# A change to a kernel

A Trainium2 kernel in raw Bass. Each change is traced through the code before it is run; then its result is given, and at the end why.

## The inputs

From the reference program:

~~~python
kernel_name = 'mk_metaformer_d1_conv_nchw128_r2_27ddea'
_drawn_inputs = setup_inputs
def setup_inputs(seed: int=0):
    np.random.seed(seed)
    _w = jnp.asarray
    def _rec_inputs():
        import jax
        import jax.numpy as jnp
        _gk = jax.random.key(seed)
        x = -7.109e-05 + 0.9999 * jax.random.normal(jax.random.fold_in(_gk, 1), (8, 64, 128, 128), jnp.float32)
        return x
    x = _rec_inputs()
    def _L0_conv_setup():
        import jax, jax.numpy as jnp
        import numpy as np
        C = 64
        GROUPS = 8
        EPS = 1e-05
        key = jax.random.key(seed)
        ks = jax.random.split(key, 7)
        x = jax.random.normal(ks[0], (8, C, 128, 128), dtype=jnp.float32)
        gn_w = jax.random.normal(ks[1], (C,), dtype=jnp.float32) * 0.02 + 1.0
        gn_b = jax.random.normal(ks[2], (C,), dtype=jnp.float32) * 0.02
        w1 = jax.random.normal(ks[3], (C, C), dtype=jnp.float32) * (1.0 / np.sqrt(C))
        b1 = jax.random.normal(ks[4], (C,), dtype=jnp.float32) * 0.02
        w2 = jax.random.normal(ks[5], (C, C), dtype=jnp.float32) * (1.0 / np.sqrt(C))
        b2 = jax.random.normal(ks[6], (C,), dtype=jnp.float32) * 0.02
        return {'x': x, 'gn_w': gn_w, 'gn_b': gn_b, 'w1': w1, 'b1': b1, 'w2': w2, 'b2': b2}
    _L0_conv_all = _L0_conv_setup()
    _L0_conv_in = {k: v for k, v in _L0_conv_all.items() if k in ('gn_w', 'gn_b', 'w1', 'b1', 'w2', 'b2')}
    del _L0_conv_all
    def _L0_ffn_setup():
        import jax, jax.numpy as jnp
        import numpy as np
        B, S, D, E, H, O, K = (256, 1024, 64, 32, 256, 64, 8)
        key = jax.random.key(seed)
        k0, k1, k2, k3 = jax.random.split(key, 4)
        x = jax.random.normal(k0, (B, S, D), dtype=jnp.float32)
        gate_w = jax.random.normal(k1, (E, D), dtype=jnp.float32) * (1.0 / np.sqrt(D))
        gate_b = jnp.zeros((E,), dtype=jnp.float32)
        weight1 = jax.random.uniform(k2, (E, D + 1, H), dtype=jnp.float32, minval=-1.0, maxval=1.0) * (1.0 / np.sqrt(D + 1))
        weight2 = jax.random.uniform(k3, (E, H + 1, O), dtype=jnp.float32, minval=-1.0, maxval=1.0) * (1.0 / np.sqrt(H + 1))
        return {'x': x, 'gate_w': gate_w, 'gate_b': gate_b, 'weight1': weight1, 'weight2': weight2}
    _L0_ffn_all = _L0_ffn_setup()
    _L0_ffn_in = {k: v for k, v in _L0_ffn_all.items() if k in ('gate_w', 'gate_b', 'weight1', 'weight2')}
    del _L0_ffn_all
    return {'x': x, 'L0_conv_gn_w': _L0_conv_in['gn_w'], 'L0_conv_gn_b': _L0_conv_in['gn_b'], 'L0_conv_w1': _L0_conv_in['w1'], 'L0_conv_b1': _L0_conv_in['b1'], 'L0_conv_w2': _L0_conv_in['w2'], 'L0_conv_b2': _L0_conv_in['b2'], 'L0_ffn_gate_w': _L0_ffn_in['gate_w'], 'L0_ffn_gate_b': _L0_ffn_in['gate_b'], 'L0_ffn_weight1': _L0_ffn_in['weight1'], 'L0_ffn_weight2': _L0_ffn_in['weight2']}
def setup_inputs(seed=0):
    import zlib
    import numpy as np
    out = dict(_drawn_inputs(seed))
    spreads = {'L0_ffn_gate_b': (0.0, 0.8)}
    factors = {'L0_conv_gn_w': 7.238,
     'L0_conv_gn_b': 8.0,
     'L0_conv_b1': 21.524,
     'L0_conv_b2': 5.331,
     'L0_ffn_gate_w': 8.0,
     'L0_ffn_weight1': 8.0,
     'L0_ffn_weight2': 8.0}
    for name, (base, spread) in spreads.items():
        noise = np.random.default_rng([zlib.crc32(name.encode()), seed]).standard_normal(out[name].shape)
        drawn = base * np.exp(spread * noise) if base else spread * noise
        out[name] = jnp.asarray(drawn.astype(out[name].dtype))
    for name, factor in factors.items():
        out[name] = (out[name] * factor).astype(out[name].dtype)
    return out
~~~

## The kernel

This version passes the check below. Parts that the changes do not touch are left out, as marked.

~~~python
from contextlib import ExitStack
import concourse.bass as bass
from concourse import mybir
F32 = mybir.dt.float32
F32R = mybir.dt.float32r
U32 = mybir.dt.uint32
ALU = mybir.AluOpType
ACT = mybir.ActivationFunctionType
AX = mybir.AxisListType
P = 128
C = 64
HALVES = 2
NB = 8
PIX = 128 * 128
HW = PIX // HALVES
CH = 512
SUB = 256
UN = 2 * CH
NU = HW // UN
NCH = 2 * NU
NG = NU // 2
NE = 32
K = 8
HID = 256
EPS_C = 1e-6
EPS = 1e-5
GN_GROUP = 8
GATHERS = K * NE // P
# ... lines 29 to 31 left out
PIECES = 4
PIECE = HW // 2 // PIECES
# ... lines 34 to 59 stand in the diff
    order = [jobs_of(it)[at] for at in sorted(jobs_of(it))]
    return before + order.index((kind, k)) + 1
def mk_metaformer_kernel(nc, x, gn_w, gn_b, w1T, b1, w2T, b2, gateT, gate_b, e_w1, e_w2, *outs):
    ctx = ExitStack()
    with ctx:
        def sb(name, shape, dt=F32):
            return ctx.enter_context(nc.sbuf_tensor(name, shape, dt))
        def banks(name, n=1):
            return ctx.enter_context(nc.psum_tensor(name, [P, n * CH], F32))
        def sem(name):
            return ctx.enter_context(nc.semaphore(name))
        xs = [sb(f"xs{i}", [P, HW]) for i in range(2)]
# ... lines 72 to 78 stand in the diff
        ident = sb("ident", [P, P])
        stat_w = sb("stat_w", [P, 8, 32])
        spread = sb("spread", [P, 16 * 64], F32R)
        second = sb("second", [P, 1])
        gsel = sb("gsel", [P, P])
        w1bd = sb("w1bd", [P, P])
# ... lines 85 to 87 left out
        gbd = sb("gbd", [P, C])
# ... lines 89 to 91 left out
        kmask = sb("kmask", [P, 4])
        esel = sb("esel", [P, NE])
# ... lines 94 to 102 left out
        gsq = sb("gsq", [P, NU])
        gs = sb("gs", [P, 2])
# ... lines 105 to 114 stand in the diff
        fpos = sb("fpos", [P, K], U32)
        mine = sb("mine", [P, 2 * GATHERS, 4])
        pick = sb("pick", [P, 2 * GATHERS])
        onehot = junk[:, 0:2 * GATHERS * 4 * CAND].bitcast(F32).rearrange("p (f r k) -> p f r k", f=GATHERS, r=4)
        gbm = sb("gbm", [P, 4])
        tval = sb("tval", [P, GATHERS])
        dexp = sb("dexp", [P, 4, PIECES])
        djunk = sb("djunk", [P, 4, PIECES])
# ... lines 123 to 146 left out
        bc, cv = banks("bc", 2), banks("cv", 2)
        pt, lgp, st1, st2 = banks("pt"), banks("lgp"), banks("st1"), banks("st2")
        bc_of = [bc[:, 0:CH], bc[:, CH:2 * CH]]
# ... lines 150 to 155 stand in the diff
        sumx_done, mean_ready, mean_steps = sem("sumx_done"), sem("mean_ready"), sem("mean_steps")
        bc_filled, bc_used = sem("bc_filled"), sem("bc_used")
        sqc_done, sumsq_done = sem("sqc_done"), sem("sumsq_done")
        lnv_done, y0_ready, rstd_steps, rstd_ready = (sem(n) for n in ("lnv_done", "y0_ready", "rstd_steps", "rstd_ready"))
        usq_done, s_done = sem("usq_done"), sem("s_done")
        gn_steps, gnred_ready, gnps_done, gnv_ready = (sem(n) for n in ("gn_steps", "gnred_ready", "gnps_done", "gnv_ready"))
        gnln_done, gny_ready, gnbias_ready, w1n_ready = (sem(n) for n in ("gnln_done", "gny_ready", "gnbias_ready", "w1n_ready"))
        c_done, h_done, d_done, x1_done = (sem(n) for n in ("c_done", "h_done", "d_done", "x1_done"))
        e_done, lcopy_done, t_done, tok_done = (sem(n) for n in ("e_done", "lcopy_done", "t_done", "tok_done"))
        sqx_done, grp_done = sem("sqx_done"), sem("grp_done")
# ... lines 166 to 172 stand in the diff
        zero_ready, ht_ready = sem("zero_ready"), sem("ht_ready")
        t2_done = sem("t2_done")
        ln_steps, rvar_ready, rln_done, ry_ready = (sem(n) for n in ("ln_steps", "rvar_ready", "rln_done", "ry_ready"))
        z_ready, pool_done, pooled_ready = (sem(n) for n in ("z_ready", "pool_done", "pooled_ready"))
        ew_in, l1_done, gelu_done, l2_done = (sem(n) for n in ("ew_in", "l1_done", "gelu_done", "l2_done"))
        eo_ready, ob_done, diag_ready = (sem(n) for n in ("eo_ready", "ob_done", "diag_ready"))
        pxr_done, eq_ready, z_done, add_done, row_ready = (
            sem(n) for n in ("pxr_done", "eq_ready", "z_done", "add_done", "row_ready"))
# ... lines 181 to 188 stand in the diff
        def half_chunk(buf, u, h, sl):
            return buf[C * h:C * h + C, UN * u + CH * sl:UN * u + CH * sl + CH]
        bc_l = bc[:].rearrange("p (sl i r) -> p i sl r", sl=2, i=2)
        def place(b, i):
            return PIECE * ((PIECES * b + i) % RING)
        def piece(b, i):
            return lg[:, place(b, i):place(b, i) + PIECE]
        def used(eng, it, kind, k):
            eng.wait_ge(bc_used, job_count(it, kind, k))
        def wait(eng, s, value):
            if value > 0:
                eng.wait_ge(s, value)
        class Steps:
            def __init__(self, eng, s, base):
                self.eng, self.sem, self.base, self.n = eng, s, base, 0
            def __call__(self, ins):
                self.n += 1
                ins.then_inc(self.sem, 1)
                self.eng.wait_ge(self.sem, self.base + self.n)
# ... lines 208 to 212 left out
        def _(sp):
            def load(b, m, slot):
                for h in range(HALVES):
                    sp.dma_start(xs[slot][C * h:C * h + C, 2 * UN * m:2 * UN * (m + 1)], x_h[b, h, :, m, :]).then_inc(x_in[m], 16)
# ... lines 217 to 229 left out
            sp.wait_ge(sumx_done, 1)
            for m in range(NG):
                load(1, m, 1)
            def load_weights(part):
                e = slice(NE // 4 * part, NE // 4 * (part + 1))
                if part == 0:
                    sp.wait_ge(grp_done, 7 * NG)
                    sp.dma_start(eb2, e_w2[:, HID, :]).then_inc(ew_in, 16)
# ... lines 238 to 275 stand in the diff
                for sub in range(2):
                    for w in range(2):
                        for sl in range(2):
                            c, q, col = 2 * w + sl, 2 * m + sub, UN * ((2 * m + w) % ring) + CH * sl + SUB * sub
                            mm = pe.matmul(dst[32 * c:32 * c + 32], stat_w[:, q, :], src[:, col:col + SUB],
                                           start=first and m == 0 and sub == 0, stop=True, skip_group_check=True)
                return mm
            def conv1(b, par, u):
# ... lines 284 to 290 left out
                mm.then_inc(c_done, 1)
            def conv2(b, u):
                pe.wait_ge(h_done, NU * b + u + 1)
                for sl, h in ((0, 0), (1, 1), (0, 1), (1, 0)):
                    r = slice(C * sl, C * sl + C)
                    mm = pe.matmul(cv[C * h:C * h + C, CH * sl:CH * sl + CH], w2bd[r, r], hid[r, CH * h:CH * h + CH],
                                   start=True, stop=True)
                mm.then_inc(d_done, 1)
# ... lines 299 to 307 stand in the diff
                wait(pe, lcopy_done, NU * b + u)
                for sl in range(2):
                    for sub in range(2):
                        for h in range(2):
                            c, col = 2 * sub + h, UN * u + CH * sl + SUB * sub
# ... lines 313 to 315 left out
            def x1_sums(b, par, m):
                if m == 0:
                    wait(pe, var2_ready, b)
                pe.wait_ge(x1_done, NU * b + 2 * m + 2)
                sum_group(st2[:, 0:SUB], xs[par], m, NU, True)
            def x1_square_sums(b, m):
                pe.wait_ge(sqx_done, NU * b + 2 * m + 2)
                sum_group(st2[:, SUB:2 * SUB], sqx, m, 2, False).then_inc(grp_done, 1)
            def x_sums(n, m):
                if m == 0:
                    wait(pe, rstd_ready, n)
                pe.wait_ge(x_in[m], 32 * (n + 1))
                mm = sum_group(st1[:, 0:SUB], xs[n % 2], m, NU, True)
                if m == NG - 1:
                    mm.then_inc(sumx_done, 1)
# ... lines 331 to 333 left out
            def spread_stat(it, at):
# ... lines 335 to 344 left out
                if kind == "S" and k == 0:
                    pe.wait_ge(rstd_ready, n + 1)
# ... lines 347 to 352 stand in the diff
                            u = L_UNITS[k] + 2 * i
                            c, w = 2 * (u % 2) + sl, 4 * C * (u // 2)
                            weights, stat = spread[32 * c:32 * c + 32, w:w + 4 * C:2], rstd2_s
                        else:
                            c, w = 2 * (k % 2) + sl, 2 * C * (2 * (k // 2) + i)
                            weights, stat = spread[32 * c:32 * c + 32, w:w + 2 * C], mean_s if kind == "C" else rstd_s
# ... lines 359 to 373 stand in the diff
                    if p2 and s >= 2 and s % 2 == 0:
                        x1_sums(b, par, s // 2 - 1)
                    if p1:
                        for m in SUMSQ_AT.get((s, 0), ()):
                            xc_square_sums(n, m)
                    spread_stat(it, (s, 1))
                    if p2 and not p1 and s in PAIR_AT:
# ... lines 381 to 387 stand in the diff
                        for m in SUMSQ_AT.get((s, 1), ()):
                            xc_square_sums(n, m)
# ... lines 390 to 415 stand in the diff
                        mm = pe.matmul(pc[0:C, NE * b:NE * b + NE], zs[:, b, g, :], esel[:],
                                       start=(g == 0), stop=(g == GATHERS - 1))
                mm.then_inc(pool_done, 1)
            def spread_pixels(p):
                pe.wait_ge(diag_ready, p + 1)
                wait(pe, eq_ready, p - 1)
                pe.matmul(bc_of[p % 2], ones[:], diags[p], start=True, stop=True).then_inc(pxr_done, 1)
            pe.wait_ge(const_v, 1)
            for m in range(NG):
                x_sums(0, m)
            iteration(-1, 1, True, False)
# ... lines 427 to 434 stand in the diff
            pe.wait_ge(tok_done, NCH * NB)
            for h in range(HALVES):
                mm = pe.matmul(pt[C * h:C * h + C, 0:NE], eb2, ident[0:NE, 0:NE], start=True, stop=True)
            mm.then_inc(pex_done, 1)
            pe.wait_ge(z_ready, 1)
            pe.wait_ge(x1_done, NU * NB)
            pool_rows(0, 6)
            spread_pixels(3)
            pe.wait_ge(z_ready, 2)
            pool_rows(6, NB)
            pe.wait_ge(pooled_ready, 1)
            for e in range(NE):
                grp, slot = e // 4, e % 4
                mm = pe.matmul(h_banks[grp // 2][32 * slot:32 * slot + 32, HID * (grp % 2):HID * (grp % 2) + HID],
                               pool_f[:, NB * e:NB * e + 32], ew1[:, e, :], start=True, stop=True, skip_group_check=True)
                if e % 8 == 7:
                    mm.then_inc(l1_done, 1)
# ... lines 452 to 489 left out
        def _(act):
            def rsqrt_start(v, ln, y, eps, ln_done, y_ready, count):
                nc.scalar.activation(ln, v, ACT.Ln, bias=eps).then_inc(ln_done, 1)
                act.wait_ge(ln_done, count)
                nc.scalar.activation(y, ln, ACT.Exp, scale=-0.5).then_inc(y_ready, 1)
# ... lines 495 to 498 left out
            def relu(b, par, u):
                act.wait_ge(c_done, NU * b + u + 1)
                wait(act, d_done, NU * b + u)
                if u == 0:
                    act.wait_ge(w1n_ready, 2 * (b + 1))
                nc.scalar.activation(hid[:], cv[:], ACT.Relu, bias=b1n[:, par:par + 1]).then_inc(h_done, 1)
# ... lines 505 to 512 stand in the diff
                i = PIECES * b + u // 2
                if i >= RING:
                    act.wait_ge(expl_done, i - RING + 1)
                col = place(b, u // 2) + CH * (u % 2)
                nc.scalar.activation(lg[:, col:col + CH], lgp[:], ACT.Copy).then_inc(lcopy_done, 1)
            def square_x1(b, par, u):
                act.wait_ge(x1_done, NU * b + u + 1)
                wait(act, grp_done, NG * b + u // 2)
                nc.scalar.activation(unit(sqx, u, 2), unit(xs[par], u), ACT.Square).then_inc(sqx_done, 1)
            def square_stat(it, at):
                if at not in jobs_of(it):
                    return
                kind, k = jobs_of(it)[at]
# ... lines 526 to 532 stand in the diff
                    wait(act, usq_done, NU * n + k)
                    if k == 0:
                        wait(act, gnred_ready, 2 * n)
                        wait(act, idx_ready, it - 1)
                    nc.scalar.activation(junk[:], unit(us[n % 2], k), ACT.Square, accum_out=gsq[:, k:k + 1]).then_inc(usq_done, 1)
            def explog(t, i):
                act.wait_ge(top_ready, PIECES * t + i + 1)
                nc.scalar.activation(piece(t, i), piece(t, i), ACT.Exp, bias=nmax[:, i:i + 1],
                                     accum_out=cnd[:, 2 * CAND + i:2 * CAND + i + 1]).then_inc(expl_done, 1)
            def ln2_mean_square(t):
                act.wait_ge(grp_done, NG * (t + 1))
                nc.scalar.activation(ta[:], st2[:, 0:SUB], ACT.Square).then_inc(msq_done, 1)
            def ln2_rsqrt(t):
                act.wait_ge(var2_ready, t + 1)
                rsqrt_start(v2[:], ta[:], y2[:], 0.0, ln2_done, y2_ready, t + 1)
# ... lines 548 to 605 stand in the diff
            token_rsqrt(1, 6, NB)
            nc.scalar.preload_act_table_set("gelu_and_others")
            for i in range(4):
                act.wait_ge(l1_done, i + 1)
                nc.scalar.activation(hg[:, CH * i:CH * i + CH], h_banks[i][:], ACT.Gelu).then_inc(gelu_done, 1)
        @block.vector
        def _(dve):
            def use_spread(it, at):
                if at not in jobs_of(it):
                    return
# ... lines 616 to 622 stand in the diff
                    lt = lt.rearrange("p (i w sl r) -> p w i sl r", i=2, w=2, sl=2)[:, u % 2]
                    ins = nc.vector.tensor_tensor(lt, lt, bc_l, ALU.mult)
                elif kind == "C":
                    ins = nc.vector.tensor_tensor(unit(us[n % 2], k), unit(xs[n % 2], k), bc[:], ALU.subtract)
# ... lines 627 to 630 left out
            def x1(b, par, u):
                dve.wait_ge(d_done, NU * b + u + 1)
                dve.wait_ge(s_done, NU * b + u + 1)
                xu = unit(xs[par], u)
                nc.vector.scalar_tensor_tensor(out=xu, in0=cv[:], scalar=vecs[:, 3:4], in1=xu,
                                               op0=ALU.add, op1=ALU.add).then_inc(x1_done, 1)
            def mean(n):
                link = Steps(dve, mean_steps, MEAN_STEPS * n)
                dve.wait_ge(sumx_done, n + 1)
                link(nc.vector.tensor_copy(hi[:], st1[:, 0:SUB]))
                nc.vector.scalar_tensor_tensor(out=mean_s[:], in0=hi[:].bitcast(F32), scalar=second[:], in1=st1[:, 0:SUB],
                                               op0=ALU.mult, op1=ALU.add).then_inc(mean_ready, 1)
# ... lines 643 to 674 left out
            def ln2_variance(t, link):
                dve.wait_ge(msq_done, t + 1)
                link(nc.vector.scalar_tensor_tensor(out=v2[:], in0=st2[:, SUB:2 * SUB], scalar=EPS, in1=ta[:],
                                                    op0=ALU.add, op1=ALU.subtract))
                nc.vector.tensor_scalar(v2[:], v2[:], EPS, None, ALU.max).then_inc(var2_ready, 1)
            def ln2_rstd(t, link):
# ... lines 681 to 683 left out
                link(nc.vector.tensor_copy(hi[:], tb[:]))
                nc.vector.scalar_tensor_tensor(out=rstd2_s[:], in0=hi[:].bitcast(F32), scalar=second[:], in1=tb[:],
# ... lines 686 to 713 stand in the diff
                link(nc.vector.tensor_reduce(pick[:], mine[:], AX.X, ALU.add))
                nc.vector.tensor_tensor(gbm[:, 1:2], gate_bias[:], gbm[:, 0:1], ALU.subtract).then_inc(bias_ready, 1)
                for f in range(GATHERS):
                    ins = nc.vector.scalar_tensor_tensor(out=onehot[:, f], in0=iota[:], scalar=pick[:, GATHERS + f:GATHERS + f + 1],
                                                         in1=cpix, op0=ALU.is_equal, op1=ALU.mult)
                link(ins)
# ... lines 720 to 774 stand in the diff
                shape = [P, n1 - n0, C]
                r = rows_all.rearrange("p b g c -> p (b g) c")[:, n0:n1]
                zz = zs.rearrange("p b g c -> p (b g) c")[:, n0:n1]
                q = zsq[part][:, 0:(n1 - n0) * C].rearrange("p (n c) -> p n c", c=C)
                mean, var, y, a, rs, ws = (tr[:, i, n0:n1] for i in range(6))
# ... lines 780 to 821 left out
            dve.wait_ge(const_p, 1)
            for q in range(4):
# ... lines 824 to 826 left out
                cs(nc.vector.tensor_reduce(tb[r, 16:17], up, AX.X, ALU.add))
            nc.vector.tensor_copy(spread[:].rearrange("p (r y) -> p r y", y=C), tb[:, 0:16].unsqueeze(2).broadcast_to([P, 16, C]))
# ... lines 829 to 834 stand in the diff
            cs(ins)
            nc.vector.tensor_tensor(cen[:], ident[:], cen[:], ALU.subtract).then_inc(const_v, 1)
            dve.wait_ge(const_v, 2)
            iteration(-1, 1, True, False)
# ... lines 839 to 855 stand in the diff
            token_norm(1, 6, NB)
            dve.wait_ge(zero_ready, 1)
            dve.wait_ge(pool_done, 2)
            nc.vector.tensor_copy(pool_f[0:C, 0:NE * NB].rearrange("c (e b) -> c b e", b=NB),
                                  pc[0:C, 0:NE * NB].rearrange("c (b e) -> c b e", b=NB)).then_inc(pooled_ready, 1)
# ... lines 861 to 891 left out
        def _(pool):
# ... lines 893 to 898 left out
            for h in range(HALVES):
# ... lines 900 to 904 left out
                ins = nc.gpsimd.affine_select(out=v, in_=v, compare_op=ALU.is_ge, fill=0.0, base=GN_GROUP - 1, pattern=pat,
                                              channel_multiplier=-1)
# ... lines 907 to 913 stand in the diff
                        rows_all[:, b, g, :], None, outs[b],
                        bass.IndirectOffsetOnAxis(ap=idx_all[:, b, g:g + 1], axis=0)).then_inc(rows_in[b >= 6], 16)
            def add(n, k):
# ... lines 917 to 949 left out
    ins = {
        "x": np.ascontiguousarray(x).reshape(NB, C, PIX),
        "gn_w": L0_conv_gn_w, "gn_b": L0_conv_gn_b,
        "w1T": np.asarray(L0_conv_w1).T, "b1": L0_conv_b1,
        "w2T": np.asarray(L0_conv_w2).T, "b2": L0_conv_b2,
        "gateT": np.asarray(L0_ffn_gate_w).T, "gate_b": L0_ffn_gate_b,
# ... lines 956 to 965 left out
        args.append(nc.dram_tensor(name, (PIX, C), F32, kind="ExternalOutput").ap())
# ... lines 967 to 970 left out
~~~

## The check

Each version is built for the chip and then run in the instruction-level simulator with its race detector on. The run must end, and the outputs must be finite and agree with the reference within bounds. A version can fail by a data race, a semaphore race, a deadlock, NaN or inf, wrong values, a read of memory that it has not written, or a refusal by the build. The simulator fills memory that was never written with NaN and refuses most reads of bytes that still belong to an earlier tile.

## Change 1, to the kernel above

~~~diff
--- before.py
+++ after.py
@@ -34,26 +34,30 @@
 RING = 6
 CAND = PIECES * K
 MRG = 2 * CAND + PIECES
-SQC = 4
-L_JOBS = {(1, 1): 0, (1, 2): 1, (4, 0): 2, (4, 1): 3}
-C_JOBS = {(2, 0): 0, (2, 1): 1, (2, 2): 2, (2, 3): 3, (3, 0): 4, (3, 1): 5, (3, 2): 6, (3, 3): 7}
-S_JOBS = {(4, 3): 0, (5, 0): 1, (5, 1): 2, (5, 2): 3, (6, 0): 4, (6, 1): 5, (6, 2): 6, (7, 0): 7}
+SQC = 3
+L_JOBS = {(1, 1): 0, (1, 2): 1, (4, 1): 2, (4, 2): 3}
+C_JOBS = {(1, 3): 0, (2, 0): 1, (2, 1): 2, (2, 2): 3, (3, 0): 4, (3, 1): 5, (3, 2): 6, (4, 0): 7}
+S_JOBS = {(5, 1): 0, (5, 2): 1, (5, 3): 2, (6, 0): 3, (6, 1): 4, (6, 2): 5, (7, 0): 6, (7, 1): 7}
 LAST_L_JOBS = {(1, 1): 0, (1, 2): 1, (2, 0): 2, (2, 1): 3}
-SPOTS = 4
-SUMSQ_AT = {(2, 1): (0,), (3, 0): (1,), (3, 1): (2,), (4, 0): (3,)}
+M_JOB, LAST_M_JOB = (2, 3), (5, 3)
+SUMSQ_AT = {(2, 1): (0,), (3, 0): (1,), (4, 0): (2,), (4, 1): (3,)}
 L_UNITS = (0, 1, 4, 5)
-TOP_AT = {4: 0, 5: 1, 6: 2}
-LAST_TOP_AT = {2: 0, 3: 1, 4: 2, 5: 3}
+TOP_AT = {3: 0, 5: 1, 6: 2}
+LAST_TOP_AT = {1: 0, 2: 1, 3: 2, 4: 3}
 LATE_ADDS = (6, 7)
-PAIR_AT, NORM_AT = (4, 5, 6), (3, 4, 5)
+PAIR_AT, NORM_AT = (5, 6, 7), (5, 6, 7)
 def jobs_of(it):
-    p1, tl = it + 1 < NB, 1 <= it <= NB
+    p1, tl, m = it + 1 < NB, 1 <= it <= NB, it - 2
     jobs = {}
     if p1:
         jobs.update({at: ("C", k) for at, k in C_JOBS.items()})
         jobs.update({at: ("S", k) for at, k in S_JOBS.items()})
     if tl:
         jobs.update({at: ("L", k) for at, k in (L_JOBS if p1 else LAST_L_JOBS).items()})
+    if 0 <= m < NB - 2:
+        jobs[M_JOB] = ("M", m)
+    if it >= NB - 1:
+        jobs[LAST_M_JOB] = ("M", it - 1)
     return jobs
 def job_count(it, kind, k):
     before = sum(len(jobs_of(i)) for i in range(-1, it))
@@ -72,7 +76,7 @@
         us = [sb(f"us{i}", [P, HW]) for i in range(2)]
         lg = sb("lg", [P, RING * PIECE])
         hid = sb("hid", [P, UN])
-        tok = [sb(f"tok{i}", [P, HALVES, 4, C]) for i in range(2)]
+        tok = [sb(f"tok{i}", [P, HALVES, 8, C]) for i in range(2)]
         sqc = sb("sqc", [P, SQC * UN])
         sqx = sb("sqx", [P, 2 * UN])
         junk = sb("junk", [P, UN], mybir.dt.bfloat16)
@@ -105,10 +109,13 @@
         gt = sb("gt", [P, 12])
         b1n = sb("b1n", [P, 2])
         cnd = sb("cnd", [P, MRG])
-        mrg = sb("mrg", [P, 4, MRG])
+        cnd4 = sb("cnd4", [P, 4, MRG])
+        mrg = sb("mrg", [P, 4, MRG - CAND])
+        fold = sb("fold", [P, 4, NE])
+        pixbase = sb("pixbase", [P, CAND])
         cval = sb("cval", [P, 4 * CAND])
-        top_i = sb("top_i", [P, K], U32)
-        top_hi = sb("top_hi", [P, K], U32)
+        top_i = sb("top_i", [P, CAND], U32)
+        top_hi = sb("top_hi", [P, CAND], U32)
         nmax = sb("nmax", [P, PIECES])
         best = sb("best", [P, 2 * K])
         fval, fposf = best[:, 0:K], best[:, K:2 * K]
@@ -150,6 +157,7 @@
         pc, pd = cv[:, 0:CH], cv[:, CH:2 * CH]
         gn_p = bc[:, 0:2]
         gnb_p = bc[:, CH:CH + 1]
+        mrg_p = bc[:, 0:4 * MRG]
         h_banks, t_banks, add_banks = (pd, lgp, pt, st2), (bc_of[0], pc, st1, bc_of[1]), (pt, st2)
         w_in, x_in = sem("w_in"), [sem(f"x_in{m}") for m in range(NG)]
         const_p, const_v, const_d, const_t = sem("const_p"), sem("const_v"), sem("const_d"), sem("const_t")
@@ -166,7 +174,7 @@
         stored = [sem(f"stored{i}") for i in range(2)]
         msq_done, var2_ready, ln2_done, y2_ready = (sem(n) for n in ("msq_done", "var2_ready", "ln2_done", "y2_ready"))
         ln2_steps, rstd2_ready = sem("ln2_steps"), sem("rstd2_ready")
-        top_steps, top_ready, expl_done, mrg_in = (sem(n) for n in ("top_steps", "top_ready", "expl_done", "mrg_in"))
+        top_steps, top_ready, expl_done, cnd4_ready = (sem(n) for n in ("top_steps", "top_ready", "expl_done", "cnd4_ready"))
         mrg_steps, bias_ready, tval_done, idx_ready = (sem(n) for n in ("mrg_steps", "bias_ready", "tval_done", "idx_ready"))
         rows_in = [sem("rows_in0"), sem("rows_in1")]
         scattered = [sem(f"scattered{i}") for i in range(len(outs))]
@@ -181,8 +189,8 @@
         pex_done, ebias_ready = sem("pex_done"), sem("ebias_ready")
         pool_steps, const_steps = sem("pool_steps"), sem("const_steps")
         x_h = x.rearrange("b c (h m n) -> b h c m n", h=HALVES, m=NG)
-        out_ts = [o.rearrange("(h j p t) c -> j p h (t c)", h=HALVES, j=NCH, p=P) for o in outs]
-        MEAN_STEPS, RSTD_STEPS, GN_STEPS, LN2_STEPS, TOP_STEPS, MRG_STEPS = 1, 4, 7, 5, 4, 11
+        out_ts = [o.rearrange("(h u p t) c -> u p h (t c)", h=HALVES, u=NU, p=P) for o in outs]
+        MEAN_STEPS, RSTD_STEPS, GN_STEPS, LN2_STEPS, TOP_STEPS, MRG_STEPS = 1, 4, 7, 5, 11, 11
         def unit(buf, u, ring=NU):
             j = u % ring
             return buf[:, UN * j:UN * (j + 1)]
@@ -238,38 +246,24 @@
                 sp.dma_start(ew1[:, e], e_w1[e].rearrange("e d n -> d e n")).then_inc(ew_in, 16)
                 for k in range(2):
                     sp.dma_start(ew2[:, e, k, :], e_w2[e, k * P:(k + 1) * P, :].rearrange("e p o -> p e o")).then_inc(ew_in, 16)
-            def merge(m):
-                sp.wait_ge(top_ready, PIECES * (m + 1))
-                sp.wait_ge(expl_done, PIECES * (m + 1))
-                wait(sp, idx_ready, m)
-                for g in range(4):
-                    for r in range(4):
-                        sp.dma_start(mrg[NE * g:NE * g + NE, r, :], cnd[NE * r:NE * r + NE, :]).then_inc(mrg_in, 16)
-            def store(b, u, sl):
-                j = 2 * u + sl
-                sp.wait_ge(tok_done, NCH * b + j + 1)
-                sp.dma_start(out_ts[b][j], tok[sl][:].rearrange("p h t c -> p h (t c)")).then_inc(stored[sl], 16)
+            def store(b, u):
+                sp.wait_ge(tok_done, NCH * b + 2 * u + 2)
+                sp.dma_start(out_ts[b][u], tok[u % 2][:].rearrange("p h t c -> p h (t c)")).then_inc(stored[u % 2], 16)
             def iteration(it, par):
-                b, m = it, it - 2
+                b = it
                 for s in range(NU + 1):
                     if it == NB - 1 and 2 <= s <= 5:
                         load_weights(s - 2)
+                    if it + 2 < NB and s % 2 == 1 and s >= 3:
+                        sp.wait_ge(grp_done, NG * b + (s - 3) // 2 + 1)
+                        load(it + 2, (s - 3) // 2, par)
                     if s >= 1:
-                        store(b, s - 1, 0)
-                        if it + 2 < NB and s % 2 == 1 and s >= 3:
-                            sp.wait_ge(grp_done, NG * b + (s - 3) // 2 + 1)
-                            load(it + 2, (s - 3) // 2, par)
-                        if s == 1 and m >= 0:
-                            merge(m)
-                        if s == 7 and it == NB - 1:
-                            merge(it - 1)
-                        store(b, s - 1, 1)
+                        store(b, s - 1)
                 if it + 2 < NB:
                     sp.wait_ge(grp_done, NG * b + NG)
                     load(it + 2, NG - 1, par)
             for it in range(NB):
                 iteration(it, it % 2)
-            merge(NB - 1)
         @block.tensor
         def _(pe):
             def sum_group(dst, src, m, ring, first):
@@ -299,9 +293,8 @@
             def tokens(b, par, u, sl):
                 pe.wait_ge(x1_done, NU * b + u + 1)
                 wait(pe, tok_done, NCH * b + 2 * u + sl)
-                col = UN * u + CH * sl
                 for k in range(4):
-                    mm = pe.transpose(pt[:, P * k:P * k + P], xs[par][:, col + k:col + CH:4], ident[:])
+                    mm = pe.transpose(pt[:, P * k:P * k + P], unit(xs[par], u)[:, 4 * sl + k:UN:8], ident[:])
                 mm.then_inc(t_done, 1)
             def logits(b, par, u):
                 pe.wait_ge(x1_done, NU * b + u + 1)
@@ -347,6 +340,11 @@
                 if at == min(jobs_of(it)):
                     wait(pe, w1n_ready, 2 * min(it + 1, NB))
                 wait(pe, bc_used, job_count(it, kind, k) - 1)
+                if kind == "M":
+                    pe.wait_ge(cnd4_ready, k + 1)
+                    pe.matmul(mrg_p, fold[:].rearrange("p g e -> p (g e)"), cnd4[:].rearrange("p r c -> p (r c)"),
+                              start=True, stop=True).then_inc(bc_filled, 1)
+                    return
                 for i in range(2):
                     for sl in range(2):
                         if kind == "L":
@@ -359,15 +357,40 @@
                         mm = pe.matmul(bc[:, CH * sl + SUB * i:CH * sl + SUB * i + SUB], weights,
                                        stat[32 * c:32 * c + 32, :], start=True, stop=True)
                 mm.then_inc(bc_filled, 1)
+            def boundary(it, par):
+                b, last, n = it, it - 1, it + 1
+                if b < NB:
+                    pe.wait_ge(gnred_ready, 2 * (b + 1))
+                    if b == 0:
+                        pe.wait_ge(const_p, 2)
+                        pe.wait_ge(w_in, 16 * 18)
+                    pe.matmul(gn_p, gsel[:], gs[:], start=True, stop=True).then_inc(gnps_done, 1)
+                if last >= 0:
+                    tokens(last, 1 - par, NU - 1, 0)
+                    logits(last, 1 - par, NU - 1)
+                    x1_sums(last, 1 - par, NG - 1)
+                    tokens(last, 1 - par, NU - 1, 1)
+                if b < NB:
+                    pe.wait_ge(gnbias_ready, b + 1)
+                    pe.matmul(gnb_p, w1bd[:], gt[:, 7:8], start=True, stop=True).then_inc(gnps_done, 1)
+                    conv1(b, par, 0)
+                if last >= 0:
+                    x1_square_sums(last, NG - 1)
+                if n < NB:
+                    x_sums(n, 0)
+                    x_sums(n, 1)
+                if b < NB:
+                    conv2(b, 0)
+                if n < NB:
+                    x_sums(n, 2)
             def iteration(it, par, p1, p2):
                 b, n = it, it + 1
-                for s in range(NU):
+                for s in range(0 if not p2 else 1, NU):
                     if p2:
                         conv1(b, par, s)
-                    if p2 and s >= 1:
                         tokens(b, par, s - 1, 0)
                     spread_stat(it, (s, 0))
-                    if p2 and s >= 1:
+                    if p2:
                         logits(b, par, s - 1)
                     if p2 and s >= 3 and s % 2 == 1:
                         x1_square_sums(b, (s - 3) // 2)
@@ -381,7 +404,6 @@
                         spread_pixels(PAIR_AT.index(s))
                     if p2:
                         conv2(b, s)
-                    if p2 and s >= 1:
                         tokens(b, par, s - 1, 1)
                     spread_stat(it, (s, 2))
                     if p1:
@@ -390,26 +412,6 @@
                         if s == 1 and p2:
                             x_sums(n, NG - 1)
                     spread_stat(it, (s, 3))
-                if p2:
-                    tokens(b, par, NU - 1, 0)
-                    logits(b, par, NU - 1)
-                if p1:
-                    pe.wait_ge(gnred_ready, 2 * (n + 1))
-                    if not p2:
-                        pe.wait_ge(const_p, 2)
-                        pe.wait_ge(w_in, 16 * 18)
-                    pe.matmul(gn_p, gsel[:], gs[:], start=True, stop=True).then_inc(gnps_done, 1)
-                if p2:
-                    x1_sums(b, par, NG - 1)
-                    tokens(b, par, NU - 1, 1)
-                if p1 and n + 1 < NB:
-                    for m in range(NG - 1):
-                        x_sums(n + 1, m)
-                if p2:
-                    x1_square_sums(b, NG - 1)
-                if p1:
-                    pe.wait_ge(gnbias_ready, n + 1)
-                    pe.matmul(gnb_p, w1bd[:], gt[:, 7:8], start=True, stop=True).then_inc(gnps_done, 1)
             def pool_rows(b0, b1):
                 for b in range(b0, b1):
                     for g in range(GATHERS):
@@ -427,8 +429,11 @@
             pe.matmul(lgp[:, 0:C], cen[:], gbd[:], start=True, stop=True).then_inc(const_t, 1)
             pe.wait_ge(const_v, 3)
             for it in range(0, NB - 1):
+                boundary(it, it % 2)
                 iteration(it, it % 2, True, True)
+            boundary(7, 1)
             iteration(7, 1, False, True)
+            boundary(8, 0)
             for at in sorted(jobs_of(8)):
                 spread_stat(8, at)
             pe.wait_ge(ew_in, 16 * 13)
@@ -505,8 +510,8 @@
             def token_copy(b, u, sl):
                 j = NCH * b + 2 * u + sl
                 act.wait_ge(t_done, j + 1)
-                wait(act, stored[sl], 16 * (j // 2))
-                nc.scalar.activation(tok[sl][:].rearrange("p h t c -> p t h c"),
+                wait(act, stored[u % 2], 16 * ((NU * b + u) // 2))
+                nc.scalar.activation(tok[u % 2][:, :, 4 * sl:4 * sl + 4].rearrange("p h t c -> p t h c"),
                                      pt[:].rearrange("p (t h c) -> p t h c", t=4, h=2), ACT.Copy).then_inc(tok_done, 1)
             def logits_copy(b, u):
                 act.wait_ge(e_done, NU * b + u + 1)
@@ -526,7 +531,7 @@
                 n = it + 1
                 if kind == "C":
                     used(act, it, kind, k)
-                    wait(act, sumsq_done, NG * n + k // 2 - 1)
+                    wait(act, sumsq_done, NG * n + (k - 1) // 2 if k >= SQC else NG * n)
                     nc.scalar.activation(unit(sqc, k, SQC), unit(us[n % 2], k), ACT.Square).then_inc(sqc_done, 1)
                 if kind == "S":
                     used(act, it, kind, k)
@@ -548,58 +553,63 @@
             def merge_exps(m):
                 act.wait_ge(bias_ready, m + 1)
                 nc.scalar.activation(tval[:], pick[:, 0:GATHERS], ACT.Exp, bias=gbm[:, 1:2]).then_inc(tval_done, 1)
-                nc.scalar.activation(dexp[:], mrg[:, :, 0:CAND:K], ACT.Exp, bias=gbm[:, 1:2]).then_inc(tval_done, 1)
+                nc.scalar.activation(dexp[:], cval[:, 0:4 * CAND:K].rearrange("p (r i) -> p r i", r=4), ACT.Exp,
+                                     bias=gbm[:, 1:2]).then_inc(tval_done, 1)
+            def boundary(it, par):
+                b, last, m = it, it - 1, it - 2
+                if b < NB:
+                    act.wait_ge(gnv_ready, b + 1)
+                    rsqrt_start(gt[:, 3:4], gt[:, 8:9], gt[:, 4:5], 0.0, gnln_done, gny_ready, b + 1)
+                if last >= 0:
+                    token_copy(last, NU - 1, 0)
+                    square_x1(last, 1 - par, NU - 1)
+                    logits_copy(last, NU - 1)
+                    token_copy(last, NU - 1, 1)
+                if b < NB:
+                    relu(b, par, 0)
+                if last >= 0:
+                    ln2_mean_square(last)
+                    ln2_rsqrt(last)
+                if 0 <= m < NB - 2:
+                    explog(m, PIECES - 1)
             def iteration(it, par, p1, p2):
                 b, n, t, m = it, it + 1, it - 1, it - 2
                 tops = TOP_AT if p1 else LAST_TOP_AT
-                for s in range(NU):
+                for s in range(0 if not p2 else 1, NU):
                     if p2:
                         relu(b, par, s)
-                    if p2 and s == 0 and t >= 0:
-                        ln2_rsqrt(t)
-                    if s == 0 and m >= 0:
-                        explog(m, PIECES - 1)
-                    if p2 and s >= 1:
                         token_copy(b, s - 1, 0)
                     square_stat(it, (s, 0))
-                    if p2 and s >= 1:
+                    if p2:
                         logits_copy(b, s - 1)
+                    square_stat(it, (s, 1))
+                    if p2:
+                        token_copy(b, s - 1, 1)
+                        square_x1(b, par, s - 1)
+                    square_stat(it, (s, 2))
                     if p1 and s == 4:
                         act.wait_ge(sumsq_done, NG * (n + 1))
                         act.wait_ge(const_v, 2)
                         nc.scalar.activation(lnv[:], st1[:, SUB:2 * SUB], ACT.Ln, bias=gt[:, 10:11]).then_inc(lnv_done, 1)
                         act.wait_ge(lnv_done, n + 1)
                         nc.scalar.activation(y0[:], lnv[:], ACT.Exp, scale=-0.5).then_inc(y0_ready, 1)
-                    square_stat(it, (s, 1))
-                    if p2 and s >= 1:
-                        token_copy(b, s - 1, 1)
-                        square_x1(b, par, s - 1)
-                    square_stat(it, (s, 2))
                     square_stat(it, (s, 3))
                     if t >= 0 and s in tops:
                         explog(t, tops[s])
-                    if s == 1 and m >= 0:
+                    if s == 3 and 0 <= m < NB - 2:
                         merge_exps(m)
+                    if it == NB - 1 and s == 6:
+                        merge_exps(t)
                     if p2 and not p1 and s == NORM_AT[1]:
                         token_rsqrt(0, 0, 6)
-                    if p2 and not p1 and s == 7:
-                        merge_exps(t)
-                if p2:
-                    token_copy(b, NU - 1, 0)
-                    logits_copy(b, NU - 1)
-                if p1:
-                    act.wait_ge(gnv_ready, n + 1)
-                    rsqrt_start(gt[:, 3:4], gt[:, 8:9], gt[:, 4:5], 0.0, gnln_done, gny_ready, n + 1)
-                if p2:
-                    square_x1(b, par, NU - 1)
-                    token_copy(b, NU - 1, 1)
-                    ln2_mean_square(b)
             nc.scalar.preload_act_table_set("natural_log_exp_and_others")
             iteration(-1, 1, True, False)
             for it in range(0, NB - 1):
+                boundary(it, it % 2)
                 iteration(it, it % 2, True, True)
+            boundary(7, 1)
             iteration(7, 1, False, True)
-            ln2_rsqrt(7)
+            boundary(8, 0)
             for i in range(PIECES):
                 explog(7, i)
             merge_exps(7)
@@ -616,7 +626,11 @@
                 kind, k = jobs_of(it)[at]
                 n, t = it + 1, it - 1
                 dve.wait_ge(bc_filled, job_count(it, kind, k))
-                if kind == "L":
+                if kind == "M":
+                    m4 = mrg_p.rearrange("p (r c) -> p r c", r=4)
+                    nc.vector.tensor_copy(cval[:].rearrange("p (r k) -> p r k", r=4), m4[:, :, 0:CAND])
+                    ins = nc.vector.tensor_copy(mrg[:], m4[:, :, CAND:])
+                elif kind == "L":
                     u = L_UNITS[k]
                     dve.wait_ge(lcopy_done, NU * t + u + 3)
                     lt = lg[:, place(t, u // 2):place(t, u // 2) + 2 * PIECE]
@@ -686,28 +700,30 @@
                                                op0=ALU.mult, op1=ALU.add).then_inc(rstd2_ready, 1)
                 assert link.n == LN2_STEPS, link.n
             def top(t, i):
-                link = Steps(dve, top_steps, TOP_STEPS * (PIECES * t + i))
-                pix = cnd[:, CAND + K * i:CAND + K * (i + 1)]
+                link = Steps(dve, top_steps, TOP_STEPS * t + 2 * i)
                 for k in range(2 * (i // 2), 2 * (i // 2) + 2):
                     used(dve, t + 1, "L", k)
-                if i == 0:
-                    wait(dve, mrg_in, 256 * t)
                 link(nc.vector.max(cnd[:, K * i:K * i + K], piece(t, i)))
-                link(nc.vector.max_index(top_i[:], cnd[:, K * i:K * i + K], piece(t, i)))
-                nc.vector.tensor_scalar(nmax[:, i:i + 1], cnd[:, K * i:K * i + 1], -1.0, None, ALU.mult)
+                nc.vector.tensor_scalar(nmax[:, i:i + 1], cnd[:, K * i:K * i + 1], -1.0, None, ALU.mult).then_inc(top_ready, 1)
+                link(nc.vector.max_index(top_i[:, K * i:K * i + K], cnd[:, K * i:K * i + K], piece(t, i)))
+            def candidates(t):
+                link = Steps(dve, top_steps, TOP_STEPS * t + 2 * PIECES)
+                pix = cnd[:, CAND:2 * CAND]
                 link(nc.vector.tensor_scalar(top_hi[:], top_i[:], 0xFFFFFF00, None, ALU.bitwise_and))
                 link(nc.vector.scalar_tensor_tensor(out=pix, in0=top_i[:], scalar=rowoff[:], in1=top_hi[:],
                                                     op0=ALU.add, op1=ALU.add))
-                nc.vector.tensor_scalar(pix, pix, float(2 * PIECE * i), None, ALU.add).then_inc(top_ready, 1)
-                assert link.n == TOP_STEPS, link.n
-            def merge(m):
+                link(nc.vector.tensor_tensor(pix, pix, pixbase[:], ALU.add))
+                assert link.n + 2 * PIECES == TOP_STEPS, link.n
+                dve.wait_ge(expl_done, PIECES * (t + 1))
+                nc.vector.tensor_tensor(cnd4[:], cnd[:].unsqueeze(1).broadcast_to([P, 4, MRG]),
+                                        kmask[:].unsqueeze(2).broadcast_to([P, 4, MRG]), ALU.mult).then_inc(cnd4_ready, 1)
+            def merge_pixels(it, m):
                 link = Steps(dve, mrg_steps, MRG_STEPS * m)
-                cpix, csum = mrg[:, :, CAND:2 * CAND], mrg[:, :, 2 * CAND:]
-                dve.wait_ge(mrg_in, 256 * (m + 1))
-                link(nc.vector.tensor_copy(cval[:].rearrange("p (r k) -> p r k", r=4), mrg[:, :, 0:CAND]))
+                used(dve, it, "M", m)
+                cpix = mrg[:, :, 0:CAND]
                 link(nc.vector.max(fval, cval[:]))
                 link(nc.vector.max_index(fpos[:], fval, cval[:]))
-                nc.vector.tensor_copy(fposf, fpos[:])
+                link(nc.vector.tensor_copy(fposf, fpos[:]))
                 link(nc.vector.tensor_tensor(gbm[:, 0:1], fval[:, 0:1], gate_bias[:], ALU.add))
                 link(nc.vector.tensor_tensor(mine[:], best[:].rearrange("p (a k) -> p a k", k=4),
                                              kmask[:].unsqueeze(1).broadcast_to([P, 2 * GATHERS, 4]), ALU.mult))
@@ -720,55 +736,64 @@
                 link(nc.vector.tensor_reduce(pxf[:], onehot.rearrange("p f r k -> p f (r k)"), AX.X, ALU.add))
                 nc.vector.tensor_copy(idx_all[:, m, :], pxf[:])
                 nc.vector.tensor_copy(px_all[:, m, :], pxf[:])
+                return link
+            def merge_values(m, link):
                 dve.wait_ge(tval_done, 2 * (m + 1))
-                link(nc.vector.tensor_tensor(djunk[:], dexp[:], csum, ALU.mult))
+                link(nc.vector.tensor_tensor(djunk[:], dexp[:], mrg[:, :, CAND:], ALU.mult))
                 link(nc.vector.tensor_reduce(gbm[:, 2:3], djunk[:].rearrange("p r k -> p (r k)"), AX.X, ALU.add))
                 link(nc.vector.reciprocal(gbm[:, 3:4], gbm[:, 2:3]))
                 nc.vector.tensor_scalar(tv_all[:, m, :], tval[:], gbm[:, 3:4], None, ALU.mult).then_inc(idx_ready, 1)
                 assert link.n == MRG_STEPS, link.n
+            def boundary(it, par):
+                b, last, m = it, it - 1, it - 2
+                if b < NB:
+                    group_norm(b)
+                if 0 <= m < NB - 2:
+                    top(m, PIECES - 1)
+                if last >= 0:
+                    link2 = Steps(dve, ln2_steps, LN2_STEPS * last)
+                    ln2_variance(last, link2)
+                if b < NB:
+                    x1(b, par, 0)
+                if last >= 0:
+                    ln2_rstd(last, link2)
+                if 0 <= m < NB - 2:
+                    candidates(m)
             def iteration(it, par, p1, p2):
                 b, n, t, m = it, it + 1, it - 1, it - 2
                 tops = TOP_AT if p1 else LAST_TOP_AT
-                for s in range(NU):
-                    if s == 0 and t >= 0:
-                        link2 = Steps(dve, ln2_steps, LN2_STEPS * t)
-                        ln2_variance(t, link2)
-                    if s == 0 and m >= 0:
-                        top(m, PIECES - 1)
+                for s in range(0 if not p2 else 1, NU):
                     use_spread(it, (s, 0))
                     use_spread(it, (s, 1))
-                    if p1 and s == 1:
-                        if not p2:
-                            mean(n)
                     if p2:
                         x1(b, par, s)
-                    if s == 0 and t >= 0:
-                        ln2_rstd(t, link2)
-                    if p1 and s == 1 and p2:
+                    use_spread(it, (s, 2))
+                    if p1 and s == 1:
                         mean(n)
-                    use_spread(it, (s, 2))
-                    if t >= 0 and p1 and s in tops:
-                        top(t, tops[s])
                     if p1 and s == 4:
                         rstd(n)
                     use_spread(it, (s, 3))
-                    if t >= 0 and not p1 and s in tops:
+                    if t >= 0 and s in tops:
                         top(t, tops[s])
-                    if s == 1 and m >= 0:
-                        merge(m)
+                    if s == 2 and 0 <= m < NB - 2:
+                        link3 = merge_pixels(it, m)
+                    if s == 3 and 0 <= m < NB - 2:
+                        merge_values(m, link3)
                     if p2 and not p1:
                         if s == 2:
                             nc.vector.memset(ones[:], 1.0)
+                        if s == 4:
+                            candidates(t)
+                        if s == 5:
+                            link3 = merge_pixels(it, t)
+                        if s == 6:
+                            merge_values(t, link3)
                         if s in NORM_AT:
                             token_norm(0, 0, 6, (NORM_AT.index(s),))
                         if s in PAIR_AT:
                             equal_pixels(PAIR_AT.index(s))
                         if s + 1 in PAIR_AT:
                             diagonals(PAIR_AT.index(s + 1))
-                        if s == 7:
-                            merge(t)
-                if p1:
-                    group_norm(n)
             lns = Steps(dve, ln_steps, 0)
             def token_norm(part, b0, b1, stages=(0, 1, 2)):
                 n0, n1 = GATHERS * b0, GATHERS * b1
@@ -829,6 +854,9 @@
             nc.vector.tensor_scalar(second[:], tb[:, 16:17], -1.0, None, ALU.mult)
             nc.vector.tensor_reduce(kmask[:], ident[:].rearrange("p (k e) -> p k e", k=4), AX.X, ALU.add)
             cs(nc.vector.tensor_reduce(esel[:], ident[:].rearrange("p (k e) -> p e k", k=4), AX.X, ALU.add))
+            nc.vector.tensor_copy(fold[:], esel[:].unsqueeze(1).broadcast_to([P, 4, NE]))
+            for i in range(PIECES):
+                nc.vector.memset(pixbase[:, K * i:K * i + K], float(2 * PIECE * i))
             cs(nc.vector.memset(cen[:], 0.0))
             for h in range(HALVES):
                 ins = nc.vector.memset(cen[C * h:C * h + C, C * h:C * h + C], 1.0 / C)
@@ -839,17 +867,20 @@
             dve.wait_ge(const_t, 1)
             nc.vector.tensor_copy(gcen[:], lgp[:, 0:C]).then_inc(const_v, 1)
             for it in range(0, NB - 1):
+                boundary(it, it % 2)
                 iteration(it, it % 2, True, True)
+            boundary(7, 1)
             iteration(7, 1, False, True)
-            link2 = Steps(dve, ln2_steps, LN2_STEPS * 7)
-            ln2_variance(7, link2)
+            boundary(8, 0)
             lns(nc.vector.tensor_tensor(id2[:], ident[:, 0:C], ident[:, C:P], ALU.add))
-            ln2_rstd(7, link2)
             for at in sorted(jobs_of(8)):
-                use_spread(8, at)
+                if at != LAST_M_JOB:
+                    use_spread(8, at)
             for i in range(PIECES):
                 top(7, i)
-            merge(7)
+            candidates(7)
+            use_spread(8, LAST_M_JOB)
+            merge_values(7, merge_pixels(8, 7))
             diagonals(3)
             dve.wait_ge(pex_done, 1)
             nc.vector.tensor_copy(eb2t, pt[:, 0:NE]).then_inc(ebias_ready, 1)
@@ -907,7 +938,7 @@
             ins.then_inc(const_p, 1)
             def gather(b):
                 for q in range(2):
-                    pool.wait_ge(stored[q], 16 * (NCH // 2) * (b + 1))
+                    pool.wait_ge(stored[q], 16 * (NU // 2) * (b + 1))
                 pool.wait_ge(idx_ready, b + 1)
                 for g in range(GATHERS):
                     nc.gpsimd.indirect_dma_start(
~~~

### Trace

1. Hunks in diff order.
- Constants: `SQC` 4 to 3, new C, S and L job spots, new "M" jobs on `bc`, and new `SUMSQ_AT`, `TOP_AT`, `PAIR_AT` and `NORM_AT`.
- Buffers: `tok` doubles. `cnd4`, `fold` and `pixbase` are new, `mrg` shrinks to 36 columns, and `top_i` and `top_hi` grow to 32.
- `mrg_p` takes 272 columns of `bc` bank 0. `cnd4_ready` replaces `mrg_in`. `out_ts` is per unit, and `TOP_STEPS` is 11.
- SP: the merge DMAs are removed, there is one store per unit, and loads are issued ahead of the store.
- PE: `tokens` uses stride 8, the fold matmul is added, and `boundary` is split out of `iteration`.
- ACT: `token_copy` writes half of a `tok` slot, the square wait changes, `merge_exps` reads `cval`, and `boundary` is added.
- DVE: the "M" copy is added, `top` is reordered, `candidates`, `merge_pixels` and `merge_values` are split out, and `fold` and `pixbase` are built.
- Pool: `gather` waits for `NU // 2` stores per slot.

2. `sqc` ring of three: can a square overwrite a unit still being summed? The wait is `NG * n + (k - 1) // 2 if k >= SQC else NG * n`.
- k=3 overwrites unit 0 and needs group 0, count 1. k=4 overwrites unit 1 and also needs 1.
- k=5 and k=6 overwrite units 2 and 3 and need 2. k=7 overwrites unit 4 and needs 3.
- The formula gives 1, 1, 2, 2, 3, and `unit` and `sum_group` both wrap modulo the ring. The body of `xc_square_sums` is left out, so the ring it passes is unseen.
- Liveness at the tightest place: ACT k=7 at (4,0) needs group 2, which PE issues at `(4, 0): (2,)` from units 4 and 5, already squared at (3,0) and (3,1). That does not block.

3. Loads ahead of stores. At s=3, `load(it + 2, 0, par)` overwrites units 0 and 1.
- SP already passed `store(b, 1)` at s=2, which waits for `tok_done` at NCH*b+4, so the transposes have read those units.
- `logits(b, par, 1)` and `x1_sums(b, par, 0)` precede `x1_square_sums(b, 0)` on PE. The Trainium skill's TensorE page states that matmuls complete in program order, so `grp_done` covers them.
- At s=7, group 2 (units 4 and 5) follows `store(b, 5)`. Group 3 follows `store(b, 7)`. All are covered.

4. Token layout. `unit(xs[par], u)[:, 4 * sl + k:UN:8]` selects 128 columns, the pixels 8p + 4sl + k. They land at `tok[u % 2][:, :, 4 * sl:4 * sl + 4]`, matching `"(h u p t) c"` with 2*8*128*8 = 16384. Slot reuse for u waits for 16*((NU*b+u)//2) on `stored[u % 2]`: u=0 waits 0, u=2 waits 16, and u=7 of b=0 waits 48. Each equals the number of earlier stores on that slot.

5. Fold matmul. `cnd4[p, r, c] = cnd[p, c]*kmask[p, r]`, and `fold` is `esel` repeated four times, so output (32g+e, r, c) is `cnd[32r+e, c]`, the same as the removed DMAs produced.
- The output is 272 fp32 columns in one bank. VectorE evacuates it, which PSUM allows.
- Every `cnd` column is written before the multiply: the values by `top`, the pixels by `candidates`, and the sums by `explog`, through `dve.wait_ge(expl_done, PIECES * (t + 1))`. No NaN is multiplied by zero.
- "M" has its own place in `jobs_of`. PE waits for `bc_used` of the job before it, and DVE waits for `bc_filled` through `job_count`. For it=7 the order is L0 to L3, M5 at (2,3), M6 at (5,3). For it=8 it is L0 to L3, then M7.

6. Boundary: is there a cycle?
- DVE `group_norm(b)` feeds PE `gn_p`, and ACT's rsqrt comes first in its boundary. PE `tokens(last, ..., 1)` needs ACT's first token copy, which follows that rsqrt.
- `conv1(b, par, 0)` feeds `relu(b, par, 0)`. `x1_square_sums(last, 3)` feeds `ln2_mean_square`, which feeds `ln2_variance`. `conv2` feeds DVE `x1(b, par, 0)`, after which `ln2_rstd` finds `y2_ready`.
- `explog(m, 3)` then feeds `candidates(m)`. No printed wait points backward.

7. `top` as rewritten. Who may touch `piece(t, i)` once `top_ready` rises? In the old order, `max` and `max_index` were both linked and the last instruction carried `top_ready`. The new lines are:
- `link(nc.vector.max(cnd[:, K * i:K * i + K], piece(t, i)))`
- `nc.vector.tensor_scalar(nmax[:, i:i + 1], ...).then_inc(top_ready, 1)`
- `link(nc.vector.max_index(top_i[:, K * i:K * i + K], cnd[...], piece(t, i)))`

The increment belongs to the `nmax` instruction, and `max_index`, which reads all of `piece(t, i)`, is issued after it. `explog` opens with `act.wait_ge(top_ready, PIECES * t + i + 1)` and then runs `nc.scalar.activation(piece(t, i), piece(t, i), ACT.Exp, ...)`, which overwrites the same bytes.

8. First trip: it=1, t=0, with `TOP_AT` giving `top(0, 0)` at s=3. DVE issues `max`, waits on `top_steps`, then issues `nmax`, which raises `top_ready` to 1, then `max_index` over `lg[:, 0:PIECE]`. ACT reaches `explog(0, 0)` at the end of s=3, waits for 1, and writes `lg[:, 0:PIECE]`. `max_index` raises `top_steps`, on which only DVE is seen to wait. Nothing printed holds the Exp until `max_index` has read the piece.

9. Does some other wait order them?
- For piece 3 of pairs 0 to 5 it does: in `boundary`, ACT runs `ln2_rsqrt(last)` before `explog(m, PIECES - 1)`, and its `var2_ready` comes from DVE after `top(m, 3)`, whose `max_index` is linked.
- For pieces 0, 1 and 2 in `iteration`, no such wait stands between. In the tail, `for i in range(PIECES): explog(7, i)` likewise follows `top_ready` alone.
- The engines are independent processors that synchronise only through semaphores, by the Trainium skill's overview. The DVE read and the ACT write are therefore unordered, a write after read in SBUF. If the Exp gets ahead, `max_index` searches exponentials for raw logits and the indices are wrong as well.

10. Remaining places, briefly. `merge_exps` reads `cval` after `bias_ready`, and that increment follows linked DVE steps that come after the "M" copy. `top_i` columns are now separate per piece, and `candidates` uses them after linked `max_index` calls: 2*4+3 = 11 matches `TOP_STEPS`. `MRG_STEPS` loses the `cval` link and gains the `fposf` link. `pixbase` and `fold` are written in the constant phase before a linked memset. SBUF growth is small: `tok` adds 4 KiB, `sqc` gives 4 KiB back, and the rest adds about 1.4 KiB. The whole total cannot be formed.

11. Weighing. The fold, the ring and the boundary hold up on the printed lines. The early `top_ready` leaves `max_index` and the in-place Exp over `piece(t, i)` unordered on every schedule, first at it=1, s=3. Wrong indices are only a possible consequence and come later. The forecast is a data race reported between the VectorE read and the ScalarE write of `lg`.

Verdict before the run: it fails with a data race (chance of passing: 4 in 100).

### Result

The version failed with a data race.

~~~text
RaceCondition: Single-core race (core 0)
READ(gbd) without proper synchronization with prior op WRITE(gbd) that updates w_in to 240, but this READ only waited on w_in >= 0. The prior op is SDMA packets on HWDGE queue of SP (qSPDynamicHW) engines 0,1,2,3,4,5,6,7,8,9,10,11,12,13,14,15 (#22 on engine 0).
Prior Instruction I-75 :  SP DMACopy out=[dt.float32@gbd_set:[[64, 64], [1, 32]]] in=[dt.float32@in_gateT_set:[[32, 64], [1, 32]]] queue=qSPDynamicHW mode=Copy oob_is_err=True cce_op=AluOpType.bypass single_packet=False ant_dge_precooked=False  update:S[w_in]+=16
Current Instruction I-459 :  PE Matmult out=[dt.float32@lgp_set:[[512, 128], [1, 64]]] in=[dt.float32@gbd_set:[[64, 128], [1, 64]], dt.float32@w1n1_set:[[128, 128], [1, 128]]] start_tensor_calc=True stop_tensor_calc=True tile_size=(128, 128) tile_position=(0, 0)  update:S[const_t]++1
~~~

## Trying a fix

The matmul into `lgp` (I-459) reads `gbd` with no wait for the SP load (I-75), which raises `w_in` to 240. Formerly `iteration(-1, ...)` ended with `const_p` 2 and `w_in` 16 * 18 = 288. The change moved both waits to `boundary(0, ...)`, after this matmul. They must precede it; moving them back still covers `boundary`.
Two other printed orders also break. Step 7's `max_index` must finish before `top_ready`. At it=7, s=5, PE runs `spread_pixels(0)` into `bc_of[0]`, then M6 at (5, 3) into the same bank; DVE calls `equal_pixels(0)`, which likely reads that bank, only after M6. Placing `mrg_p` in bank 1 spares it, and `diag_ready` 2 holds `spread_pixels(1)` until DVE has issued the M6 copy.

~~~diff
--- before.py
+++ after.py
@@ -158,5 +158,5 @@
         gn_p = bc[:, 0:2]
         gnb_p = bc[:, CH:CH + 1]
-        mrg_p = bc[:, 0:4 * MRG]
+        mrg_p = bc[:, CH:CH + 4 * MRG]
         h_banks, t_banks, add_banks = (pd, lgp, pt, st2), (bc_of[0], pc, st1, bc_of[1]), (pt, st2)
         w_in, x_in = sem("w_in"), [sem(f"x_in{m}") for m in range(NG)]
@@ -362,7 +362,4 @@
                 if b < NB:
                     pe.wait_ge(gnred_ready, 2 * (b + 1))
-                    if b == 0:
-                        pe.wait_ge(const_p, 2)
-                        pe.wait_ge(w_in, 16 * 18)
                     pe.matmul(gn_p, gsel[:], gs[:], start=True, stop=True).then_inc(gnps_done, 1)
                 if last >= 0:
@@ -427,4 +424,6 @@
                 x_sums(0, m)
             iteration(-1, 1, True, False)
+            pe.wait_ge(const_p, 2)
+            pe.wait_ge(w_in, 16 * 18)
             pe.matmul(lgp[:, 0:C], cen[:], gbd[:], start=True, stop=True).then_inc(const_t, 1)
             pe.wait_ge(const_v, 3)
@@ -705,6 +704,6 @@
                     used(dve, t + 1, "L", k)
                 link(nc.vector.max(cnd[:, K * i:K * i + K], piece(t, i)))
+                link(nc.vector.max_index(top_i[:, K * i:K * i + K], cnd[:, K * i:K * i + K], piece(t, i)))
                 nc.vector.tensor_scalar(nmax[:, i:i + 1], cnd[:, K * i:K * i + 1], -1.0, None, ALU.mult).then_inc(top_ready, 1)
-                link(nc.vector.max_index(top_i[:, K * i:K * i + K], cnd[:, K * i:K * i + K], piece(t, i)))
             def candidates(t):
                 link = Steps(dve, top_steps, TOP_STEPS * t + 2 * PIECES)
~~~

The full weight count now precedes the `gbd` read, and the linked `max_index` precedes every `top_ready`. No semaphore total changes. The fold's 272 columns still fit one bank, and bank 1 is free when M6 and M7 arrive: `bc_used` covers the L jobs, and `diag_ready` holds the later pixel spreads. The waits add no printed cycle. The main risk is another order in the left-out aliases or Pool lines, so passing is more likely than not, without certainty. Chance of passing: 66 in 100.

The patched version passed the check.

The run confirms the patch as a whole: no race remains on `gbd`, and no later fault appears. It was not run on a chip. "They must precede it" is too wide: the message asks only for `w_in`, and nothing printed ties `const_p` 2 to this read. The `top_ready` and `mrg_p` hunks were not tested alone; the bank hunk rests on the left-out `equal_pixels`. The patch gives up the overlap of Exp with `max_index`.

## Why change 1 failed

The usual rule, and the one missed here, is that a read of what a DMA writes needs a wait, on the reading engine or carried to it through other semaphores, that covers the full completion count. It comes from the message and from the Trainium skill's DMA page: only the full semaphore count means that the data has landed. Before the change, PE's own wait under `if not p2:` protected the setup matmul as well as the group-norm matmuls. On a chip nothing orders the load before the matmul, so stale `gbd` can reach `gcen`; harm is possible, though not run.

The trace in hindsight. The verdict, a data race, came true, but the pair that step 11 forecast is not the one reported: steps 7 to 9 blame `max_index` against the in-place Exp on `lg`. No step followed the moved `w_in` wait.

Step 11 is false where it says "The fold, the ring and the boundary hold up": `boundary` held the wait that the setup matmul needed. The fold's place in `bc` bank 0 at (5, 3) is likely a second fault, not shown by a run; step 5 checked the job counts but not `spread_pixels`, which is not a job. The patched version moves `mrg_p` to bank 1.

The `max_index` hazard is likely real, though no run reported it; the patched version issues `max_index`, linked, before the `top_ready` increment. Step 2 rested on a left-out body.

To carry over. When a change moves a block that carries a semaphore wait, list every later instruction that relied on it, on that engine or through that engine's semaphores, and check that each still comes after it; here a one-time setup matmul sat between the old place and the new.
